# A change to a kernel

A Trainium2 kernel in raw Bass. Each change is traced through the code before it is run; then its result is given, and at the end why.

## The inputs

The reference program's inputs, by name, type and shape:

~~~text
L0_attn_x: float32 [2, 1024, 128]
L0_attn_Wq: float32 [128, 128]
L0_attn_Wk: float32 [8, 128]
L0_attn_Wv: float32 [8, 128]
L0_ffn_router_w: float32 [8, 128]
L0_ffn_router_b: float32 [8]
L0_ffn_gate_w: float32 [8, 128, 256]
L0_ffn_up_w: float32 [8, 128, 256]
L0_ffn_down_w: float32 [8, 256, 128]
L1_attn_Wq: float32 [256, 128]
L1_attn_Wk: float32 [256, 128]
L1_attn_Wv: float32 [1024, 128]
L1_attn_Wo: float32 [128, 1024]
L1_attn_g_weight: float32 [64]
L1_ffn_w_gate: int32 [384, 128]
L1_ffn_w_up: int32 [384, 128]
L1_ffn_w_down: int32 [128, 384]
~~~

## The kernel

This version passes the check below. Parts that the changes do not touch are left out, as marked.

~~~python
from contextlib import ExitStack
import numpy as np
import concourse.bass as bass
from concourse import mybir
F32, F32R, BF16, I32 = mybir.dt.float32, mybir.dt.float32r, mybir.dt.bfloat16, mybir.dt.int32
ALU = mybir.AluOpType
ACT = mybir.ActivationFunctionType
AX = mybir.AxisListType
P = 128
BATCH, SEQ = 2, 1024
TOKENS = BATCH * SEQ
TILES = TOKENS // P
CH = 512
CHUNKS = TOKENS // CH
TPC = CH // P
KT = SEQ // P
# ... lines 17 to 21 left out
HG = 4
GROUPS = H0 // HG
UNITS = CHUNKS * GROUPS
HEAD_TILES = 2
ROWS, SLOTS = P // HEAD_TILES, HG // HEAD_TILES
# ... lines 27 to 31 left out
MROW = DH0 * len(PRODUCTS0)
MARKS = 3
KROWS = MROW + MARKS
EXPERTS, DFF0 = 8, 256
# ... lines 36 to 39 left out
DISPATCH_TILES = KT
# ... lines 41 to 50 left out
class Norm:
    def __init__(self, nc, ctx, tag, buf):
        self.nc, self.b = nc, buf
        sem = lambda n: ctx.enter_context(nc.semaphore(f"{tag}_{n}"))
        self.stats, self.moments, self.logv, self.rstd = sem("stats"), sem("moments"), sem("logv"), sem("rstd")
        self.normed, self.turned, self.done, self.low = sem("normed"), sem("turned"), sem("xnT"), sem("low")
# ... lines 57 to 85 left out
    def scalar_rstd(self, act, c):
# ... lines 87 to 89 left out
        nc.scalar.activation(b["logv"][:, s], b["mv"][:, s, 1], ACT.Ln, bias=b["eps"][:, 0:1]).then_inc(self.logv, 1)
# ... lines 91 to 93 left out
    def scalar_rstd_several(self, act, c, n):
# ... lines 95 to 97 left out
        nc.scalar.activation(b["logv"][:, s], b["mv"][:, s, 1], ACT.Ln, bias=b["eps"][:, 0:1]).then_inc(self.logv, n)
# ... lines 99 to 101 left out
    def vector_rstd(self, dve, c, chained):
# ... lines 103 to 105 left out
        value, guess, square = (b["root"][:, n, :] for n in range(3))
# ... lines 107 to 117 left out
        nc.vector.scalar_tensor_tensor(out=b["rstd"][:, s], in0=square, scalar=1.5, in1=guess,
                                       op0=ALU.add, op1=ALU.mult).then_inc(self.rstd, 1)
    def vector_copy(self, dve, c, banks):
        dve.wait_ge(self.turned, c + 1)
        self.nc.vector.tensor_copy(self.b["xnT"][:, CH * c:CH * (c + 1)], banks[c % 2][:, :]).then_inc(self.done, 1)
    def tensor(self, pe, c, banks):
        nc, b = self.nc, self.b
        if c >= 2:
            pe.wait_ge(self.done, c - 1)
        for k in range(TPC):
            t = TPC * c + k
            pe.wait_ge(self.normed, t + 1)
            mm = nc.tensor.transpose(banks[c % 2][:, P * k:P * (k + 1)], self.row(t), b["ident"][:])
        mm.then_inc(self.turned, 1)
    def scalar_copy(self, act, c, banks):
        act.wait_ge(self.turned, c + 1)
        self.nc.scalar.activation(self.b["xnT"][:, CH * c:CH * (c + 1)], banks[c % 2][:, :],
                                  ACT.Copy).then_inc(self.done, 1)
    def scalar_high(self, act, c, bank, parts):
        act.wait_ge(self.turned, c + 1)
        self.nc.scalar.activation(parts[:, 0, CH * c:CH * (c + 1)], bank[:, :], ACT.Copy).then_inc(self.done, 1)
    def vector_low(self, dve, c, bank, parts):
        cols = slice(CH * c, CH * (c + 1))
        dve.wait_ge(self.done, c + 1)
        self.nc.vector.tensor_tensor(parts[:, 1, cols], bank[:, :], parts[:, 0, cols].bitcast(F32),
                                     ALU.subtract).then_inc(self.low, 1)
class Router:
    PARTS = (range(0, CHUNKS // 2), range(CHUNKS // 2, CHUNKS))
    LOGITS, SPOTS, COUNTS = 0, P, 2 * P
    def __init__(self, nc, sem, sb, xnT, norm, gates, spot):
        self.nc, self.xnT, self.norm = nc, xnT, norm
        self.gates, self.spot = gates, spot
        self.weights, self.bias = sb("rw_sb", [P, EXPERTS]), sb("rb_sb", [P, EXPERTS])
        self.rank = sb("rank", [P, EXPERTS])
        self.small = {n: sb(f"router_{n}", [P, TILES, EXPERTS]) for n in ("logit", "prob", "rest", "mark")}
        self.narrow = {n: sb(f"router_{n}", [P, TILES]) for n in ("max", "sum", "inv", "p1", "p2", "first")}
        self.sel = sb("router_sel", [P, 2, TILES, EXPERTS])
        self.chosen = sb("router_chosen", [P, DISPATCH_TILES, EXPERTS], BF16)
        self.picked = sb("router_picked", [P, 2, DISPATCH_TILES, EXPERTS])
        self.slot = sb("router_slot", [P, DISPATCH_TILES, EXPERTS])
        self.over, self.ahead = sb("router_over", [P, EXPERTS, DISPATCH_TILES]), sb("router_ahead", [P, EXPERTS, EXPERTS])
        self.tiles_of, self.start = sb("router_tiles", [P, EXPERTS]), sb("router_start", [P, EXPERTS])
        self.begun = sb("router_begun", [P, SLOT_TILES, EXPERTS - 1])
        self.owner, self.count = sb("router_owner", [P, 2, SLOT_TILES + 1], I32), sb("router_count", [P, SLOT_TILES])
        self.row = sb("router_row", [P, 2, DISPATCH_TILES])
# ... lines 163 to 168 stand in the diff
            sem(f"s_r_{n}") for n in ("chosen", "counts", "spot", "owner"))
        self.steps = 0
    def part_tiles(self, part):
        return slice(TPC * self.PARTS[part][0], TPC * (self.PARTS[part][-1] + 1))
    def gpsimd_constants(self, pool, tri, ident):
        nc = self.nc
        for e in range(EXPERTS):
            nc.gpsimd.memset(self.rank[:, e:e + 1], float(EXPERTS - e)).then_inc(self.s_rank, 1)
        nc.gpsimd.memset(self.ahead_rows[:, :, :], 0.0).then_inc(self.s_rank, 1)
        pool.wait_ge(self.s_rank, EXPERTS + 1)
        for e in range(1, EXPERTS):
            nc.gpsimd.memset(self.ahead_rows[:, e, 0:e], float(P)).then_inc(self.s_rank, 1)
        nc.gpsimd.iota(self.rows[:, :], [[P, SLOT_TILES]], base=0, channel_multiplier=0,
                       allow_small_or_imprecise_dtypes=True).then_inc(self.s_rank, 1)
        nc.gpsimd.memset(self.every[:, :], 1.0).then_inc(self.s_rank, 1)
        nc.gpsimd.tensor_tensor(self.before[:, :], tri[:, :], ident[:, :], ALU.subtract).then_inc(self.s_rank, 1)
        pool.wait_ge(self.s_rank, 2 * EXPERTS + 3)
    def tensor(self, pe, part, c, bank):
        pe.wait_ge(self.s_loaded, 32)
        pe.wait_ge(self.norm.done, c + 1)
        for t in range(TPC * c, TPC * (c + 1)):
            at = EXPERTS * (t - self.part_tiles(part).start)
            mm = self.nc.tensor.matmul(bank[:, at:at + EXPERTS], self.xnT[:, P * t:P * (t + 1)], self.weights[:],
                                       start=True, stop=True)
        mm.then_inc(self.s_logit, 1)
    def tensor_counts(self, pe, part, bank):
        pe.wait_ge(self.s_rank, 2 * EXPERTS + 3)
        pe.wait_ge(self.s_chosen, part + 1)
        count = DISPATCH_TILES * EXPERTS
        flat = self.chosen[:, :, :].rearrange("p t e -> p (t e)")
        self.nc.tensor.matmul(bank[:, self.SPOTS:self.SPOTS + count], self.before[:], flat, start=True, stop=False)
        for j in range(1, DISPATCH_TILES):
            self.nc.tensor.matmul(bank[:, self.SPOTS + EXPERTS * j:self.SPOTS + count], self.every[:],
                                  flat[:, 0:count - EXPERTS * j], start=False, stop=(j == DISPATCH_TILES - 1))
        for t in range(DISPATCH_TILES):
            mm = self.nc.tensor.matmul(bank[:, self.COUNTS:self.COUNTS + EXPERTS], self.every[:], self.chosen[:, t, :],
                                       start=(t == 0), stop=(t == DISPATCH_TILES - 1))
        mm.then_inc(self.s_counts, 1)
    def scalar_exp(self, act, part):
        s = self.part_tiles(part)
        act.wait_ge(self.s_shift, part + 1)
        self.nc.scalar.activation(self.small["prob"][:, s, :], self.small["logit"][:, s, :], ACT.Exp).then_inc(self.s_prob, 1)
    def chained(self, dve, instruction):
        self.steps += 1
        instruction.then_inc(self.s_route, 1)
        dve.wait_ge(self.s_route, self.steps)
    def views(self, part):
        s = self.part_tiles(part)
        count = s.stop - s.start
        wide = lambda name: self.narrow[name][:, s].unsqueeze(2).to_broadcast([P, count, EXPERTS])
        per_tile = lambda tile: tile[:].unsqueeze(1).to_broadcast([P, count, EXPERTS])
# ... lines 220 to 233 stand in the diff
        self.chained(dve, v.tensor_reduce(narrow["first"], small["mark"], axis=AX.X, op=ALU.max))
        self.chained(dve, v.tensor_tensor(small["sel1"], small["mark"], wide("first"), ALU.is_equal))
    def vector_second(self, dve, part):
        v = self.nc.vector
        small, narrow, wide, per_tile = self.views(part)
        self.chained(dve, v.scalar_tensor_tensor(out=small["rest"], in0=small["sel1"], scalar=BELOW, in1=small["logit"],
                                                 op0=ALU.mult, op1=ALU.add))
        self.chained(dve, v.tensor_reduce(narrow["p2"], small["rest"], axis=AX.X, op=ALU.max))
        self.chained(dve, v.tensor_tensor(small["mark"], small["rest"], wide("p2"), ALU.is_equal))
        self.chained(dve, v.tensor_tensor(small["mark"], small["mark"], per_tile(self.rank), ALU.mult))
        self.chained(dve, v.tensor_reduce(narrow["first"], small["mark"], axis=AX.X, op=ALU.max))
        self.chained(dve, v.tensor_tensor(small["sel2"], small["mark"], wide("first"), ALU.is_equal))
        v.tensor_tensor(self.chosen[:, :, :], small["sel1"], small["sel2"], ALU.add).then_inc(self.s_chosen, 1)
    def vector_shift(self, dve, part):
        v = self.nc.vector
        small, narrow, wide, per_tile = self.views(part)
        v.tensor_tensor(small["logit"], small["logit"], wide("max"), ALU.subtract).then_inc(self.s_shift, 1)
    def vector_gates(self, dve, part):
        v = self.nc.vector
        small, narrow, wide, per_tile = self.views(part)
        s = self.part_tiles(part)
        dve.wait_ge(self.s_prob, part + 1)
        self.chained(dve, v.tensor_reduce(narrow["sum"], small["prob"], axis=AX.X, op=ALU.add))
        self.chained(dve, v.reciprocal(narrow["inv"], narrow["sum"]))
        self.chained(dve, v.tensor_tensor(small["prob"], small["prob"], wide("inv"), ALU.mult))
        for j, name in enumerate(("p1", "p2")):
            self.chained(dve, v.tensor_tensor(small["mark"], self.sel[:, j, s, :], small["prob"], ALU.mult))
            self.chained(dve, v.tensor_reduce(narrow[name], small["mark"], axis=AX.X, op=ALU.add))
        self.chained(dve, v.tensor_tensor(narrow["sum"], narrow["p1"], narrow["p2"], ALU.add))
        self.chained(dve, v.reciprocal(narrow["inv"], narrow["sum"]))
        self.chained(dve, v.tensor_tensor(self.gates[:, 0, s], narrow["p1"], narrow["inv"], ALU.mult))
        self.chained(dve, v.tensor_tensor(self.gates[:, 1, s], narrow["p2"], narrow["inv"], ALU.mult))
    def vector_starts(self, dve, part, bank):
        v = self.nc.vector
        count = DISPATCH_TILES
        square = [P, EXPERTS, EXPERTS]
        totals = bank[:, self.COUNTS:self.COUNTS + EXPERTS]
        dve.wait_ge(self.s_counts, part + 1)
        self.chained(dve, v.tensor_tensor(self.over[:, :, :], totals.unsqueeze(2).to_broadcast([P, EXPERTS, count]),
                                          self.rows[:, 0:count].unsqueeze(1).to_broadcast([P, EXPERTS, count]), ALU.is_gt))
        self.chained(dve, v.tensor_reduce(self.tiles_of[:, :], self.over[:, :, :], axis=AX.X, op=ALU.add))
        self.chained(dve, v.tensor_tensor(self.ahead[:, :, :], self.tiles_of[:, :].unsqueeze(1).to_broadcast(square),
                                          self.ahead_rows[:, :, :], ALU.mult))
        self.chained(dve, v.tensor_reduce(self.start[:, :], self.ahead[:, :, :], axis=AX.X, op=ALU.add))
    def vector_spots(self, dve, part, bank):
        v = self.nc.vector
        s = self.part_tiles(part)
        count = DISPATCH_TILES
# ... lines 282 to 288 left out
        dve.wait_ge(self.s_spot, part + 1)
    def vector_owners(self, dve, part):
# ... lines 291 to 295 left out
        v.tensor_copy(self.owner[0:1, part, 0:SLOT_TILES], self.count[0:1, :]).then_inc(self.s_owner, 1)
class Dispatch:
    def __init__(self, nc, norm, x, gates, spot, router, returned, sorted_x, sorted_y, s_scatter, s_stored, s_gather, s_acc):
        self.nc, self.norm, self.x, self.gates, self.spot, self.router = nc, norm, x, gates, spot, router
# ... lines 300 to 304 left out
    def gpsimd_scatter(self, pool, h):
        pool.wait_ge(self.router.s_spot, h + 1)
        pool.wait_ge(self.norm.normed, DISPATCH_TILES * (h + 1))
        for t in range(DISPATCH_TILES):
            for j in range(2):
                self.nc.gpsimd.indirect_dma_start(self.sorted_x[h], self.row(h, t, j), self.norm.row(DISPATCH_TILES * h + t), None).then_inc(self.s_scatter, 16)
# ... lines 311 to 315 left out
    def gpsimd_gather(self, pool, h, tiles):
        self.wait_stored(pool, h)
        if h:
            pool.wait_ge(self.s_acc, 2 * DISPATCH_TILES * h)
# ... lines 320 to 322 left out
    def vector_add(self, dve, h, t):
        tile = DISPATCH_TILES * h + t
        dve.wait_ge(self.s_gather[t // 2], 64 * (h + 1))
        for j in range(2):
            self.nc.vector.scalar_tensor_tensor(out=self.x[:, tile, :], in0=self.returned[:, j, t, :],
                                                scalar=self.gates[:, j, tile:tile + 1], in1=self.x[:, tile, :],
                                                op0=ALU.mult, op1=ALU.add).then_inc(self.s_acc, 1)
# ... lines 330 to 342 left out
class Operands:
    GROUPS = (((0, 2), (2, 8)), ((0, 8),))
    FIRST = 4
# ... lines 346 to 365 left out
    def wait_group(self, engine, c):
        engine.wait_ge(self.s_group[c], OPERAND_COPIES * self.FIRST // 2)
    def groups(self, m):
        return self.GROUPS[self.place(m)[1]]
    def tensor_project(self, pe, m, bank):
        bt, half, c, which = self.place(m)
        first = SEQ * bt + CH * c
# ... lines 373 to 393 left out
    def copy_group(self, queue, m, n, signal, which_products=range(len(PRODUCTS1))):
        _, half, c, which = self.place(m)
        first, last = self.groups(m)[n]
        for i in which_products:
            queue.dma_start(self.arenas[half][DF * i:DF * (i + 1), which, first:last, CH * c:CH * (c + 1)],
                            self.slot(m)[DF * first:DF * last, PRODUCTS1[i][which], :]).then_inc(signal, 16)
# ... lines 400 to 416 left out
class Values:
    TILE_ORDER = (0, 3, 1, 2, 7, 6, 5, 4)
    def __init__(self, nc, sem, tokens, weights, tiles):
        self.nc, self.tokens, self.weights, self.tiles = nc, tokens, weights, tiles
# ... lines 421 to 426 left out
    def tensor(self, pe, n, bank):
        bt, half, kt = self.place(n)
        token, column = SEQ * bt + P * kt, CH * half
        for i, (xp, wp) in enumerate(((0, 0), (0, 1), (1, 0))):
            mm = self.nc.tensor.matmul(bank[:, :], self.tokens[:, xp, token:token + P], self.weights[:, wp, column:column + CH],
                                       start=(i == 0), stop=(i == 2))
        mm.then_inc(self.s_v, 1)
    def vector_copy(self, dve, n, bank):
        dve.wait_ge(self.s_v, n + 1)
        self.nc.vector.tensor_copy(self.tiles[self.place(n)[2]], bank[:, :]).then_inc(self.s_vcopy, 1)
def build(nc, x_in, wq0, wq0_first, wk0, wv0, marks0, rw, rb, gate_w, up_w, down_w, wqk1, wv1, wo1, g1, wg2, wu2, wd2, out):
    ctx = ExitStack()
    with ctx:
        def sb(name, shape, dt=F32):
            return ctx.enter_context(nc.sbuf_tensor(name, shape, dt))
        def sem(name):
            return ctx.enter_context(nc.semaphore(name))
# ... lines 444 to 452 left out
        pair_banks = [ctx.enter_context(nc.psum_tensor(f"pair{i}", [P, 2, CH], F32)) for i in range(2)]
# ... lines 454 to 465 left out
        s_gather = [sem(f"s_e_gather{t}") for t in range(DISPATCH_TILES // 2)]
# ... lines 467 to 478 left out
        norm_banks = [pair_banks[0][:, 0, :], pair_banks[1][:, 0, :]]
# ... lines 480 to 488 left out
        router = Router(nc, sem, sb_first, xnT, norms[1], gates, spot)
# ... lines 490 to 493 left out
        attention0 = first_attention(nc, ctx, sb_first, sem, b, norms, norm_banks, banks, pair_banks, router, expert_weights, dispatch,
# ... lines 495 to 503 left out
        mixture = experts(nc, ctx, sb_first, sem, b, values, tokens, probs, norms, norm_banks, banks, pair_banks, expert_weights, dispatch,
# ... lines 505 to 510 left out
        dense = feed_forward(nc, ctx, sb, sem, b, norms, norm_banks, banks, pair_banks, probs, w_int, w_out, tokens, s_scaled, s_added, s_log, out)
        attention1 = second_attention(nc, ctx, sb, sem, b, norms, norm_banks, banks, pair_banks, operands, probs, work,
# ... lines 513 to 543 left out
def first_attention(nc, ctx, sb, sem, b, norms, norm_banks, banks, pair_banks, router, expert_weights, dispatch,
# ... lines 545 to 547 left out
    q_op = arena[:, :].rearrange("r (u s n) -> r u s n", u=UNITS, s=SLOTS)
# ... lines 549 to 560 left out
    tops = sb("tops", [P, UNITS, TPC, HG])
# ... lines 562 to 567 left out
    norm, next_norm = norms[0], norms[1]
# ... lines 569 to 574 left out
    s_mx, s_red = sem("s_mx"), sem("s_red")
# ... lines 576 to 580 left out
    MAXES = TPC * HG
    EXPS = HG * KT
    NDMA = 16 * HEAD_TILES
    SETS = [(r, n) for r in range(HEAD_TILES) for n in range(len(PRODUCTS0))]
    COPIES = 16 * len(SETS)
# ... lines 586 to 606 stand in the diff
            ring += [("score", EXPS * u + HG * kt + h) for h in range(HG)]
    turn_of = {entry: e for e, entry in enumerate(ring)}
    def ring_bank(kind, n):
        return score_banks[turn_of[kind, n] % len(score_banks)]
    def turn_of_maximum(n):
        u, k = divmod(n - MAXES - EARLY, MAXES)
        return n + max(0, u - 1) + (1 if u >= 1 and k > OUTPUT_AFTER else 0)
    def turn_of_output(u):
        if u >= UNITS - 2:
            return MAXES * UNITS + u
        return turn_of_maximum(MAXES * (u + 2) + EARLY + OUTPUT_AFTER) + 1
    def output_bank(u):
        return banks[2][:, :] if u == UNITS - 1 else pair_banks[turn_of_output(u) % 2][:, 1, :]
    def item(n):
        u, i = divmod(n, MAXES)
# ... lines 622 to 628 left out
    def tensor(pe):
        def project_k(c, bank):
            pe.wait_ge(norm.done, c + 1)
# ... lines 632 to 635 left out
        def project_q(c, bank):
            pe.wait_ge(norm.done, c + 1)
            nc.tensor.matmul(bank[:, :], wq_sb[:], xnT[:, CH * c:CH * (c + 1)],
                             start=True, stop=True).then_inc(s_qproj, 1)
        def project_v(bt, bank):
            pe.wait_ge(norm.done, 2 * bt + 2)
# ... lines 642 to 645 left out
        def maximum(n, half):
            u, t, h = item(n)
            if half == 0:
# ... lines 649 to 652 left out
                pe.wait_ge(s_k, CHUNKS if u >= UNITS // 2 else 2)
                if turn_of_maximum(n) >= 2:
                    pe.wait_ge(s_red, turn_of_maximum(n) - 1)
            first_key = (u // (UNITS // 2)) * SEQ + half * CH
            mm = nc.tensor.matmul(pair_banks[turn_of_maximum(n) % 2][:, half, :], query_rows(u, h, MROW)[:, P * t:P * (t + 1)],
# ... lines 658 to 660 left out
        def wait_for_bank(kind, n):
            turn = turn_of[kind, n] - len(score_banks)
            if turn < 0:
                return
            reader, m = ring[turn]
            if reader == "score":
                pe.wait_ge(s_exp, m + 1)
            elif reader == "negated":
                pe.wait_ge(s_ncopied, m + 1)
            else:
                consumed(MIDDLE[m])
        def scores(u, kt, h):
            n = EXPS * u + HG * kt + h
            wait_for_bank("score", n)
            key = (u // (UNITS // 2)) * SEQ + P * kt
            nc.tensor.matmul(ring_bank("score", n)[:, :], k_op[row_tile(h, KROWS), key:key + P], query_rows(u, h, KROWS),
                             start=True, stop=True).then_inc(s_sc, 1)
        def values(u, kt, half):
            pe.wait_ge(s_exp, u * EXPS + HG * (kt + 1))
            tile = (u // (UNITS // 2)) * KT + kt
# ... lines 681 to 685 left out
            if half:
                mm.then_inc(s_pv, 1)
        def consumed(task):
            name, n = task
            if name == "query":
# ... lines 691 to 696 stand in the diff
                pe.wait_ge(s_v, n + 1)
        def perform(u):
            name, n = MIDDLE[u]
            bank = ring_bank("task", u)
            wait_for_bank("task", u)
            if name == "query":
# ... lines 703 to 708 stand in the diff
                project_v(n, bank)
        def negated(u, bank):
            pe.wait_ge(s_nparts, u + 1)
            for t in range(TPC):
                mm = nc.tensor.transpose(bank[:, :].bitcast(BF16)[0:MARKS * HG, P * t:P * (t + 1)],
                                         neg_parts[:, t, :, :, :].rearrange("p r n s -> p (r n s)"), ident16[:])
            mm.then_inc(s_nt, 1)
        def outputs(u):
            turn = turn_of_output(u)
            pe.wait_ge(s_pvcopy, u + 1)
            pe.wait_ge(s_red, turn - 1)
# ... lines 720 to 722 left out
        def unit(u):
            last = u == UNITS - 1
            def part_of_maximum(kt, n):
                n, half = MAXES * (u + 1) + EARLY + 2 * kt + n // 2, n % 2
                if n < UNITS * MAXES:
                    maximum(n, half)
            def part_of_values(kt, half):
                if kt:
                    if kt == 1 and u and half == 0:
                        pe.wait_ge(s_pvcopy, u)
                    values(u, kt - 1, half)
                elif u:
                    values(u - 1, KT - 1, half)
# ... lines 736 to 742 stand in the diff
                    negated(u + 1, ring_bank("negated", u + 1))
                scores(u, kt, 0)
                part_of_maximum(kt, 0)
# ... lines 746 to 754 stand in the diff
                scores(u, kt, 3)
                part_of_maximum(kt, 3)
# ... lines 757 to 766 stand in the diff
        pe.wait_ge(s_const, 3)
        for c in range(2):
            norm.tensor(pe, c, banks)
        pe.wait_ge(s_w0, 80)
        project_k(0, banks[3])
# ... lines 772 to 778 left out
        for n in range(MAXES + 2):
# ... lines 780 to 783 left out
        for n in range(MAXES + 2, MAXES + EARLY):
# ... lines 785 to 789 left out
        for u in range(UNITS):
            unit(u)
        for half in range(2):
            values(UNITS - 1, KT - 1, half)
        pe.wait_ge(s_red, turn_of_output(UNITS - 2) + 1)
    def tensor_last(pe):
        pe.wait_ge(s_pvcopy, UNITS)
        for t in range(TPC):
            mm = nc.tensor.transpose(output_bank(UNITS - 1)[:, P * t:P * (t + 1)], pv_sb[:, P * t:P * (t + 1)], ident[:])
        mm.then_inc(s_mx, 1)
    def scalar(act):
        def high_k(c, bank):
# ... lines 802 to 804 left out
            nc.scalar.activation(k_high[:], bank[:, :], ACT.Identity, bias=marks[:, 2:3]).then_inc(s_khi, 1)
# ... lines 806 to 835 left out
        def exponentials(u, kt):
            for h in range(HG):
# ... lines 838 to 840 left out
                bank = ring_bank("score", EXPS * u + HG * kt + h)
# ... lines 842 to 853 left out
        def perform(u):
            name, n = MIDDLE[u]
            bank = ring_bank("task", u)
            if name == "query":
                copy_q(n, bank)
            elif name == "turn":
                norm.scalar_copy(act, n, [bank, bank])
            elif name == "key":
                copy_k(n, bank)
            else:
                copy_v(n, bank)
# ... lines 865 to 871 stand in the diff
                exponentials(u, kt)
                if kt == 0 and u:
                    result(u - 1)
                if kt == 2 and u in NORM_UNIT:
                    norm.scalar_rstd(act, NORM_UNIT[u])
                if u == NEXT_RSTD and kt == 2:
                    next_norm.scalar_rstd_several(act, 0, 2)
                if last and kt == NEXT_EXP:
                    router.scalar_exp(act, 0)
                if last and kt == THIRD_RSTD:
                    next_norm.scalar_rstd(act, 2)
# ... lines 883 to 901 left out
        for r, n in SETS[1::2]:
            first = ROWS * r + DH0 * n
            act.dma_start(q_op[first:first + DH0, 0:GROUPS, :, :].rearrange("d u s n -> d (u s n)"),
                          q_parts[ROWS * r:ROWS * (r + 1), 0, PRODUCTS0[n][0], :]).then_inc(s_copied[0], 16)
        negated(0, banks[3])
        for u in range(UNITS):
            unit(u)
        result(UNITS - 1)
    def vector(dve):
        def rest_k(c, bank):
# ... lines 912 to 914 left out
            nc.vector.scalar_tensor_tensor(out=k_rest, in0=k_high[:], scalar=marks[:, 0:1],
                                           in1=bank[:, :], op0=ALU.mult, op1=ALU.add).then_inc(s_krest, 1)
        def operand_k(c):
            dve.wait_ge(s_kmid, c + 1)
            nc.vector.scalar_tensor_tensor(out=k_op[:, CH * c:CH * (c + 1)], in0=k_middle[:], scalar=marks[:, 1:2],
                                           in1=k_rest, op0=ALU.mult, op1=ALU.add).then_inc(s_k, 1)
        def rest_first(s, bank):
            dve.wait_ge(s_fhi, s + 1)
            nc.vector.scalar_tensor_tensor(out=first_rest[s], in0=first_high[:, s, :], scalar=marks[:, 3:4],
                                           in1=bank[:, :], op0=ALU.mult, op1=ALU.add).then_inc(s_frest, 1)
        def operand_first(s):
            dve.wait_ge(s_fmid, s + 1)
            nc.vector.scalar_tensor_tensor(out=q_first[:, s, :], in0=first_middle[:, s, :], scalar=marks[:, 4:5],
                                           in1=first_rest[s], op0=ALU.mult, op1=ALU.add).then_inc(s_first, 1)
# ... lines 929 to 931 left out
        def reduce(n):
            u, t, h = item(n)
            turn = turn_of_maximum(n)
            dve.wait_ge(s_mx, turn + 1)
            nc.vector.tensor_reduce(tops[:, u, t, h:h + 1], pair_banks[turn % 2][:, :, :], axis=AX.XY,
                                    op=ALU.max).then_inc(s_red, 1)
        def divide(u):
            turn = turn_of_output(u)
            bank = output_bank(u).rearrange("p (t h d) -> p t h d", t=TPC, h=HG)
            dve.wait_ge(s_mx, turn + 1)
# ... lines 942 to 945 left out
            nc.vector.tensor_tensor(ratio, bank[:, :, :, 0:DH0],
                                    recip[:, :, :].unsqueeze(3).to_broadcast([P, TPC, HG, DH0]), ALU.mult).then_inc(s_red, 1)
        def add_result(u):
            c, g = divmod(u, GROUPS)
            divide(u)
            dve.wait_ge(s_red, turn_of_output(u) + 1)
            cols = x[:, TPC * c:TPC * (c + 1), g * (HG * DH0):(g + 1) * (HG * DH0)].rearrange("p t (h d) -> p t h d", h=HG)
            nc.vector.tensor_tensor(cols, cols, ratio, ALU.add).then_inc(s_added, 1)
        def step(u):
            for k in range(MAXES):
                n = MAXES * (u + 1) + EARLY + k
                if n < UNITS * MAXES:
                    reduce(n)
                if k == 1 and u in NORM_UNIT:
                    dve.wait_ge(s_x[NORM_UNIT[u]], 16)
                    norm.statistics(dve, NORM_UNIT[u])
                if k == 1 and u in NEXT_STATISTICS:
                    dve.wait_ge(s_added, GROUPS * (NEXT_STATISTICS[u] + 1))
# ... lines 964 to 969 stand in the diff
        for c in range(2):
            norm.normalise(dve, c)
        dve.wait_ge(s_w0, 80)
        rest_k(0, banks[3])
# ... lines 974 to 979 left out
        operand_first(1)
        reduce(0)
        rest_q(0, banks[2])
        for n in range(1, MAXES + EARLY):
# ... lines 984 to 992 stand in the diff
        router.vector_spots(dve, 0, next_logits)
        router.vector_owners(dve, 0)
        dve.wait_ge(s_added, UNITS - GROUPS)
        next_norm.statistics(dve, 2)
        dve.wait_ge(s_added, UNITS - 2)
        add_result(UNITS - 2)
        router.vector_gates(dve, 0)
        next_norm.normalise(dve, 2)
        next_norm.vector_copy(dve, 2, [pair_banks[0][:, 1, :], None])
        add_result(UNITS - 1)
    def gpsimd(pool):
# ... lines 1004 to 1014 left out
        def key_operand(c):
            pool.wait_ge(s_kcopy, c - 1)
            nc.gpsimd.tensor_scalar(k_high[:], k_rest, marks[:, 2:3], None, ALU.add).then_inc(s_khi, 1)
# ... lines 1018 to 1020 left out
            nc.gpsimd.tensor_tensor(k_rest, k_rest, k_middle[:], ALU.add).then_inc(s_krest, 1)
# ... lines 1022 to 1026 left out
            nc.gpsimd.tensor_tensor(k_op[:, CH * c:CH * (c + 1)], k_rest, k_high[:], ALU.add).then_inc(s_k, 1)
        def add_ratio(u):
            c, g = divmod(u, GROUPS)
            pool.wait_ge(s_red, turn_of_output(u) + 1)
# ... lines 1031 to 1033 left out
            nc.gpsimd.tensor_tensor(cols, cols, ratio, ALU.add).then_inc(s_added, 1)
# ... lines 1035 to 1037 left out
        def parts(u):
# ... lines 1039 to 1041 left out
            pool.wait_ge(s_red, turn_of_maximum(MAXES * u + MAXES - 1) + 1)
# ... lines 1043 to 1046 left out
            nc.gpsimd.tensor_tensor(rest, top, view(0), ALU.add).then_inc(s_nrest, 1)
# ... lines 1048 to 1083 left out
        for u in range(UNITS - 1):
# ... lines 1085 to 1090 left out
            if u in NEXT_NORMALISE:
                c = NEXT_NORMALISE[u]
                next_norm.gpsimd_normalise(pool, c, lambda: pool.wait_ge(norm.turned, c + 3))
# ... lines 1094 to 1102 left out
    def sync(sp):
        def copies(c, sets):
            sp.wait_ge(s_qlo, c + 1)
            for r, n in sets:
                first = ROWS * r + DH0 * n
                sp.dma_start(q_op[first:first + DH0, GROUPS * c:GROUPS * (c + 1), :, :].rearrange("d u s n -> d (u s n)"),
                             q_parts[ROWS * r:ROWS * (r + 1), c % 2, PRODUCTS0[n][0], :]).then_inc(s_copied[c], 16)
        def rows(u):
            sp.wait_ge(s_ncopied, u + 1)
            for r in range(HEAD_TILES):
                first, each = ROWS * r + MROW, MARKS * SLOTS
# ... lines 1114 to 1123 left out
        for u in range(1, UNITS):
# ... lines 1125 to 1127 left out
            elif u - 1 in COPY_UNIT:
# ... lines 1129 to 1138 left out
        sp.wait_ge(s_ndma, NDMA * UNITS)
# ... lines 1140 to 1142 left out
def experts(nc, ctx, sb, sem, b, values, tokens, probs, norms, norm_banks, banks, pair_banks, weights, dispatch,
            operands, router, work, s_prod, s_y, s_results, s_wparts, early):
    x, ident = b["x"], b["ident"]
    S = SLOT_TILES
# ... lines 1147 to 1156 left out
    spare_banks = [pair_banks[n][:, 1, :] for n in range(2)]
    route_bank = spare_banks[0]
    norm, next_norm = norms[1], norms[2]
    LOAD_TILES = (3, 6, 7, 7)
    LOAD_STARTS = [sum(LOAD_TILES[:n]) for n in range(len(LOAD_TILES) + 1)]
    s_load = [sem(f"s_e_load{n}") for n in range(len(LOAD_TILES))]
    s_xt, s_xcopy, s_gu, s_silu, s_ht, s_htcopy, s_down = (
        sem(f"s_e_{n}") for n in ("xt", "xcopy", "gu", "silu", "ht", "htcopy", "down"))
# ... lines 1165 to 1171 stand in the diff
    BUILD_BANKS, VALUE_BANKS = (task_bank, spare_banks[0]), (spare_banks[1], down_bank)
    def sync(sp):
        def loads(h):
            sp.wait_ge(dispatch.s_scatter, dispatch.scattered(h))
            for g, signal in enumerate(s_load):
                first, last = LOAD_STARTS[g], LOAD_STARTS[g + 1]
                sp.dma_start(sorted_tiles[h][:, first:last, :],
                             dispatch.sorted_x[h][P * first:P * last, :].rearrange("(s p) d -> p s d", p=P)).then_inc(signal, 16)
# ... lines 1180 to 1189 left out
    def gpsimd(pool):
        dispatch.gpsimd_scatter(pool, 1)
        dispatch.gpsimd_gather(pool, 0, range(DISPATCH_TILES))
        for m in range(4):
            operands.gpsimd_low(pool, m)
    def tensor(pe, last_outputs):
        def turn(n):
            h, s = divmod(n, S)
            group = max(g for g in range(len(LOAD_TILES)) if LOAD_STARTS[g] <= s)
            pe.wait_ge(s_load[group], 16 * (h + 1))
            if n:
                pe.wait_ge(s_xcopy, n)
            nc.tensor.transpose(turn_bank[:, 0:P], sorted_tiles[h][:, s, :], ident[:]).then_inc(s_xt, 1)
# ... lines 1203 to 1223 left out
        def build(m):
            pe.wait_ge(next_norm.low, m // 2 + 1)
            pe.wait_ge(s_wparts, 3)
            if m >= 2:
                pe.wait_ge(operands.s_rest, m - 1)
            operands.tensor_project(pe, m, BUILD_BANKS[m % 2])
        def value(n):
# ... lines 1231 to 1236 stand in the diff
            pe.wait_ge(router.s_owner, h + 1)
            last = min(first + OWNERS, S)
            _, values_of = nc.values_load_multi_w_load_instructions(
# ... lines 1240 to 1251 stand in the diff
                owners += load_owners(h, len(owners) - S * h)
# ... lines 1253 to 1258 stand in the diff
                down(n - 2, owners[n - 2])
            if n + 2 < 2 * S:
# ... lines 1261 to 1266 stand in the diff
                if s in BUILD:
                    build(BUILD[s])
        down(2 * S - 2, owners[2 * S - 2])
        turn_hidden(2 * S - 1)
        down(2 * S - 1, owners[2 * S - 1])
        pe.wait_ge(s_y, 2 * S)
        for n in range(4):
            value(n)
    def scalar(act):
# ... lines 1276 to 1291 left out
        for n in range(2 * S):
# ... lines 1293 to 1298 left out
            if h:
                if s in TURN:
                    next_norm.scalar_high(act, TURN[s], spare_banks[TURN[s]], tokens)
# ... lines 1302 to 1312 left out
        router.scalar_exp(act, 1)
    def vector(dve):
        def slot_copy(n):
            dve.wait_ge(s_xt, n + 1)
            if n >= 3:
                dve.wait_ge(s_gu, n - 2)
            nc.vector.tensor_copy(slot_x[:, n % 3, :], turn_bank[:, 0:P]).then_inc(s_xcopy, 1)
        def product(n):
            dve.wait_ge(s_silu, n + 1)
            if n >= 2:
# ... lines 1323 to 1344 stand in the diff
                    router.vector_shift(dve, 1)
            else:
                if s in ADDS:
                    dispatch.vector_add(dve, 0, ADDS[s])
                if s in STATISTICS:
                    next_norm.statistics(dve, STATISTICS[s])
                if s in ROOTS:
                    next_norm.vector_rstd(dve, ROOTS[s], router.chained)
                if s in NORMALISE:
                    dve.wait_ge(dispatch.s_scatter, dispatch.scattered(0))
                    next_norm.normalise(dve, NORMALISE[s])
                if s in TURN:
                    next_norm.vector_low(dve, TURN[s], spare_banks[TURN[s]], tokens)
# ... lines 1358 to 1360 left out
        for n in range(4):
            values.vector_copy(dve, n, VALUE_BANKS[n % 2])
        router.vector_gates(dve, 1)
    return sync, gpsimd, tensor, scalar, vector
def second_attention(nc, ctx, sb, sem, b, norms, norm_banks, banks, pair_banks, operands, probs, work,
# ... lines 1366 to 1371 left out
    norm, next_norm = norms[2], norms[3]
# ... lines 1373 to 1376 left out
    ITEMS = [(0, 0), (0, 3), (0, 1), (0, 2), (1, 0), (1, 7), (1, 3), (1, 6), (1, 1), (1, 5), (1, 2), (1, 4)]
# ... lines 1378 to 1383 left out
    TASKS = {(0, 0): ("values", 4), (0, 1): ("values", 5), (0, 2): ("values", 6), (0, 3): ("values", 7),
             (1, 1): ("build", 4), (1, 7): ("build", 5), (2, 1): ("build", 6), (2, 7): ("build", 7),
             (3, 0): ("turn", 2), (3, 4): ("turn", 3), (3, 8): ("values", 8), (3, 10): ("values", 9),
# ... lines 1387 to 1547 left out
    def scalar(act):
        def square(g, i):
# ... lines 1550 to 1554 left out
            nc.scalar.activation(probs[:, i % 4, :, q0:CH], pair_banks[i % 2][:, :, q0:CH], ACT.Square,
                                 bias=1.0, scale=0.25).then_inc(s_square, 1)
# ... lines 1557 to 1563 left out
        def result_rstd(q):
# ... lines 1565 to 1567 left out
            nc.scalar.activation(rstd, banks[3][:, :], ACT.Ln, bias=b["eps"][:, 0:1]).then_inc(s_log, 1)
# ... lines 1569 to 1607 left out
    def vector(dve):
# ... lines 1609 to 1629 left out
        def values_copy(n):
            group, kt = n // KT, values.TILE_ORDER[n % KT]
            if group:
                last = max(i for i, (c, k) in enumerate(ITEMS) if k == kt)
                dve.wait_ge(s_sum, N * (GROUP_PAIRS * group - 1) + last + 1)
# ... lines 1635 to 1677 left out
        def add(bt, r, bank, count):
            dve.wait_ge(s_o, count)
            tiles = x[:, KT * bt + 4 * r:KT * bt + 4 * r + 4, :]
            nc.vector.tensor_tensor(tiles, bank[:, :].rearrange("p (t d) -> p t d", t=4), tiles, ALU.add).then_inc(s_added, 1)
# ... lines 1682 to 1696 left out
def feed_forward(nc, ctx, sb, sem, b, norms, norm_banks, banks, pair_banks, probs, w_int, w_out, x_ffn, s_scaled, s_added, s_log, out):
# ... lines 1698 to 1701 left out
    norm = norms[3]
# ... lines 1703 to 1705 left out
    def sync(sp):
        for n, tiles in enumerate(LEAVES):
            sp.wait_ge(s_sum, n + 1)
            sp.dma_start(out_dram[:, tiles, :], x[:, tiles, :]).then_inc(s_out, 16)
        sp.wait_ge(s_out, 16 * len(LEAVES))
    EARLY = 2
    LEAVES = [slice(TPC * c, TPC * (c + 1)) for c in range(CHUNKS - 1)] + [slice(TILES - 4, TILES - 2), slice(TILES - 2, TILES)]
# ... lines 1713 to 1743 left out
    def tensor(pe):
        norm.tensor(pe, 2, [banks[1], None])
        for c in range(EARLY):
            down(pe, c)
        pe.wait_ge(s_added, 4)
        norm.tensor(pe, 3, [None, banks[0]])
        for c in range(EARLY, CHUNKS):
            pe.wait_ge(norm.low, c + 1)
            for j in range(HT):
                gate_up(pe, c, j)
                if j == 0 and c > EARLY:
                    down(pe, c - 1)
        down(pe, CHUNKS - 1)
# ... lines 1757 to 1781 left out
    def vector(dve):
# ... lines 1783 to 1786 left out
        def add(n):
            c = min(n, CHUNKS - 1)
            dve.wait_ge(s_down, n + 1)
            tiles = LEAVES[n]
            first, last = tiles.start - TPC * c, tiles.stop - TPC * c
            nc.vector.tensor_tensor(x[:, tiles, :], down_bank(c, first)[:, P * first:P * last].rearrange("p (t d) -> p t d", d=P),
                                    x[:, tiles, :], ALU.add).then_inc(s_sum, 1)
# ... lines 1794 to 1841 left out
~~~

## The check

Each version is built for the chip and then run in the instruction-level simulator with its race detector on. The run must end, and the outputs must be finite and agree with the reference within bounds. A version can fail by a data race, a semaphore race, a deadlock, NaN or inf, wrong values, a read of memory that it has not written, or a refusal by the build. The simulator fills memory that was never written with NaN and refuses most reads of bytes that still belong to an earlier tile. The race detector takes semaphore waits and drains, with what follows from them, as order. Queue order serves between TensorE's matmuls and transposes, except in the row-tile case below; on another engine it does not order a compute instruction's write after an earlier compute instruction's read, whatever the distance. It also counts as data races, when nothing orders them, two engines on one PSUM bank and 32-partition quadrant, reads included; two matmuls from different row tiles of one tiling mode into one bank and quadrant; and two Pool instructions in which different Q7 cores both read or both write the same 16 partitions, the cores being counted from each operand's start partition. A wait on an engine's compute instruction covers its earlier compute instructions. Most reads of SBUF or PSUM bytes last written under another tensor's name are refused, padding included.

## Change 1, to the kernel above

~~~diff
--- before.py
+++ after.py
@@ -163,6 +163,7 @@
         self.rows, self.ahead_rows = sb("slot_rows", [P, SLOT_TILES]), sb("ahead_rows", [P, EXPERTS, EXPERTS])
         self.before, self.every = sb("before16", [P, P], BF16), sb("every16", [P, P], BF16)
         self.s_loaded = sem("s_router")
+        self.s_biased = sem("s_r_biased")
         self.s_rank, self.s_logit, self.s_shift, self.s_prob, self.s_route = (
             sem(f"s_r_{n}") for n in ("rank", "logit", "shift", "prob", "chain"))
         self.s_chosen, self.s_counts, self.s_spot, self.s_owner = (
@@ -220,14 +221,17 @@
         small = {n: t[:, s, :] for n, t in self.small.items()}
         small["sel1"], small["sel2"] = self.sel[:, 0, s, :], self.sel[:, 1, s, :]
         return small, {n: t[:, s] for n, t in self.narrow.items()}, wide, per_tile
-    def vector_first(self, dve, part, bank):
+    def vector_bias(self, dve, part, c, bank):
+        first = TPC * (c - self.PARTS[part][0])
+        tiles = self.small["logit"][:, TPC * c:TPC * (c + 1), :]
+        dve.wait_ge(self.s_logit, c + 1)
+        dve.wait_ge(self.s_rank, 2 * EXPERTS + 3)
+        self.nc.vector.tensor_tensor(tiles, bank[:, EXPERTS * first:EXPERTS * (first + TPC)].rearrange("p (t e) -> p t e", t=TPC),
+                                     self.bias[:].unsqueeze(1).to_broadcast([P, TPC, EXPERTS]), ALU.add).then_inc(self.s_biased, 1)
+    def vector_first(self, dve, part):
         v = self.nc.vector
         small, narrow, wide, per_tile = self.views(part)
-        count = DISPATCH_TILES
-        dve.wait_ge(self.s_logit, self.PARTS[part][-1] + 1)
-        dve.wait_ge(self.s_rank, 2 * EXPERTS + 3)
-        self.chained(dve, v.tensor_tensor(small["logit"], bank[:, 0:count * EXPERTS].rearrange("p (t e) -> p t e", t=count),
-                                          per_tile(self.bias), ALU.add))
+        dve.wait_ge(self.s_biased, self.PARTS[part][-1] + 1)
         self.chained(dve, v.tensor_reduce(narrow["max"], small["logit"], axis=AX.X, op=ALU.max))
         self.chained(dve, v.tensor_tensor(small["mark"], small["logit"], wide("max"), ALU.is_equal))
         self.chained(dve, v.tensor_tensor(small["mark"], small["mark"], per_tile(self.rank), ALU.mult))
@@ -586,21 +590,24 @@
     EARLY = 8
     FIRST_HEADS = (0, 2, 1, 3)
     ITEM_HEADS = (2, 0, 3, 1)
-    NEXT_STATISTICS, NEXT_RSTD, NEXT_NORMALISE = {9: 0, 10: 1}, 11, {11: 0, 12: 1}
-    NEXT_TURN, NEXT_LOGITS, NEXT_COUNTS, NEXT_EXP = 4, {5: 0, 6: 1}, 0, 0
+    NEXT_STATISTICS, NEXT_RSTD, NEXT_NORMALISE = {8: 0, 9: 1}, 10, {10: 0, 11: 1}
+    NEXT_COUNTS, NEXT_EXP = 5, 0
     THIRD_RSTD, THIRD_TURN = 4, 7
     FIRST_LOAD = 2
     next_logits = pair_banks[1][:, 1, :]
     NORM_UNIT = {0: 2, 1: 3}
     MIDDLE = {0: ("query", 1), 1: ("turn", 2), 2: ("turn", 3), 3: ("query", 2), 4: ("key", 2), 5: ("key", 3),
-              6: ("value", 1), 7: ("query", 3)}
+              6: ("value", 1), 7: ("query", 3), 11: ("next_turn", 0), 12: ("next_turn", 1), 13: ("logits", 0), 14: ("logits", 1)}
+    LAST_TASK_AT = 1
     COPY_UNIT = {1: 1, 4: 2, 8: 3}
     TASK_AT, NEG_AT, OUTPUT_AFTER = 4, 6, 5
     score_banks = (banks[0], banks[1], banks[3])
+    def task_at(u):
+        return LAST_TASK_AT if u == UNITS - 2 else TASK_AT
     ring = []
     for u in range(UNITS):
         for kt in range(KT):
-            if kt == TASK_AT and u in MIDDLE:
+            if u in MIDDLE and kt == task_at(u):
                 ring.append(("task", u))
             if kt == NEG_AT and u + 1 < UNITS:
                 ring.append(("negated", u + 1))
@@ -691,6 +698,10 @@
                 pe.wait_ge(s_qcopy, n)
             elif name == "turn":
                 pe.wait_ge(norm.done, n + 1)
+            elif name == "next_turn":
+                pe.wait_ge(next_norm.done, n + 1)
+            elif name == "logits":
+                pe.wait_ge(router.s_biased, n + 1)
             elif name == "key":
                 pe.wait_ge(s_kcopy, n - 1)
             else:
@@ -703,6 +714,10 @@
                 project_q(n, bank)
             elif name == "turn":
                 norm.tensor(pe, n, [bank, bank])
+            elif name == "next_turn":
+                next_norm.tensor(pe, n, [bank, bank])
+            elif name == "logits":
+                router.tensor(pe, 0, n, bank)
             elif name == "key":
                 project_k(n, bank)
             else:
@@ -736,7 +751,7 @@
             for kt in range(KT):
                 if kt == 0:
                     pe.wait_ge(s_ndma, NDMA * (u + 1))
-                if kt == TASK_AT and u in MIDDLE:
+                if u in MIDDLE and kt == task_at(u):
                     perform(u)
                 if kt == NEG_AT and not last:
                     wait_for_bank("negated", u + 1)
@@ -746,9 +761,8 @@
                 scores(u, kt, 1)
                 part_of_maximum(kt, 1)
                 part_of_values(kt, 0)
-                if u == UNITS - 2 and kt in NEXT_LOGITS:
-                    router.tensor(pe, 0, NEXT_LOGITS[kt], next_logits)
-                if last and kt == NEXT_COUNTS:
+                if u == UNITS - 2 and kt == NEXT_COUNTS:
+                    pe.wait_ge(s_red, turn_of_maximum(MAXES * UNITS - 1) + 1)
                     router.tensor_counts(pe, 0, next_logits)
                 scores(u, kt, 2)
                 part_of_maximum(kt, 2)
@@ -757,10 +771,6 @@
                 part_of_values(kt, 1)
                 if 2 * kt + 1 == OUTPUT_AFTER and u:
                     outputs(u - 1)
-                if u == UNITS - 2 and kt == NEXT_TURN:
-                    pe.wait_ge(s_red, turn_of_maximum(MAXES * UNITS - 1) + 1)
-                    for c in range(2):
-                        next_norm.tensor(pe, c, norm_banks)
                 if last and kt == THIRD_TURN:
                     pe.wait_ge(s_red, turn_of_output(UNITS - 2) + 1)
                     next_norm.tensor(pe, 2, [pair_banks[0][:, 1, :], None])
@@ -865,7 +875,7 @@
         def unit(u):
             last = u == UNITS - 1
             for kt in range(KT):
-                if kt == TASK_AT and u in MIDDLE:
+                if u in MIDDLE and kt == task_at(u) and MIDDLE[u][0] not in ("next_turn", "logits"):
                     perform(u)
                 if kt == NEG_AT and not last:
                     negated(u + 1, ring_bank("negated", u + 1))
@@ -964,6 +974,12 @@
                     next_norm.statistics(dve, NEXT_STATISTICS[u])
                 if k == OUTPUT_AFTER and u:
                     divide(u - 1)
+                if u in MIDDLE and k == 2 * task_at(u) - 1:
+                    name, c = MIDDLE[u]
+                    if name == "next_turn":
+                        next_norm.vector_copy(dve, c, [ring_bank("task", u)] * 2)
+                    if name == "logits":
+                        router.vector_bias(dve, 0, c, ring_bank("task", u))
         for c in range(2):
             dve.wait_ge(s_x[c], 16)
             norm.statistics(dve, c)
@@ -984,9 +1000,7 @@
             reduce(n)
         for u in range(UNITS - 1):
             step(u)
-        for c in range(2):
-            next_norm.vector_copy(dve, c, norm_banks)
-        router.vector_first(dve, 0, next_logits)
+        router.vector_first(dve, 0)
         router.vector_second(dve, 0)
         router.vector_shift(dve, 0)
         router.vector_starts(dve, 0, next_logits)
@@ -1165,7 +1179,7 @@
     LOAD_AFTER = 14
     COPY_AFTER = SLOT_TILES + 17
     OWNERS = 4
-    COUNTS, SPOTS, OWNED = 1, 1, 3
+    TURN3, LOGITS, FIRST, SECOND, COUNTS, STARTS, SPOTS, OWNED = 0, 1, 1, 2, 3, 3, 4, 6
     ADDS = {6: 0, 8: 1, 9: 2, 10: 3, 13: 4, 14: 5, 15: 6, 16: 7}
     STATISTICS, ROOTS, NORMALISE, TURN = {11: 0, 17: 1}, {12: 0, 18: 1}, {13: 0, 19: 1}, {14: 0, 20: 1}
     BUILD = {15: 0, 16: 1, 21: 2, 22: 3}
@@ -1231,6 +1245,7 @@
             if n >= 2:
                 pe.wait_ge(values.s_vcopy, n - 1)
             values.tensor(pe, n, VALUE_BANKS[n % 2])
+        turn(0)
         last_outputs(pe)
         pe.wait_ge(weights.s_loaded, 48 * EXPERTS)
         def load_owners(h, first):
@@ -1240,12 +1255,8 @@
                 router.owner[0:1, h, first:last], engines=[mybir.EngineType.PE], min_val=0, max_val=EXPERTS - 1,
                 skip_runtime_bounds_check_because="an owner counts the true ones of seven comparisons")
             return list(values_of)
-        router.tensor(pe, 1, 2, route_bank)
-        norm.tensor(pe, 3, spare_banks)
-        router.tensor(pe, 1, 3, route_bank)
         owners = load_owners(0, 0)
-        for n in range(2):
-            turn(n)
+        turn(1)
         for n in range(2 * S):
             h, s = divmod(n, S)
             if s % OWNERS == OWNERS - 2 and len(owners) < S * (h + 1):
@@ -1253,6 +1264,8 @@
             if n == S - 1:
                 owners += load_owners(1, 0)
             gate_up(n, owners[n])
+            if n == 0:
+                router.tensor(pe, 1, 2, route_bank)
             if n == COUNTS:
                 router.tensor_counts(pe, 1, route_bank)
             if n >= 2:
@@ -1261,6 +1274,10 @@
                 turn(n + 2)
             if n:
                 turn_hidden(n - 1)
+            if n == TURN3:
+                norm.tensor(pe, 3, spare_banks)
+            if n == LOGITS:
+                router.tensor(pe, 1, 3, route_bank)
             if h:
                 if s in TURN:
                     next_norm.tensor(pe, TURN[s], spare_banks)
@@ -1323,22 +1340,30 @@
                 dve.wait_ge(s_ht, n - 1)
             nc.vector.tensor_tensor(hidden[:, n % 2, :], silu[:, n % 2, :], gate_up_banks[n % 2][:, DFF0:2 * DFF0],
                                     ALU.mult).then_inc(s_prod, 1)
+        slot_copy(0)
         dve.wait_ge(s_results, UNITS)
         norm.statistics(dve, 3)
+        slot_copy(1)
         norm.normalise(dve, 3)
-        norm.vector_copy(dve, 3, spare_banks)
-        for n in range(2):
-            slot_copy(n)
-        router.vector_first(dve, 1, route_bank)
-        router.vector_second(dve, 1)
         for n in range(2 * S):
             h, s = divmod(n, S)
             product(n)
             if n + 2 < 2 * S:
                 slot_copy(n + 2)
             if h == 0:
+                if s == TURN3:
+                    norm.vector_copy(dve, 3, spare_banks)
+                if s == LOGITS:
+                    dve.wait_ge(router.s_logit, 4)
+                    for c in (2, 3):
+                        router.vector_bias(dve, 1, c, route_bank)
+                if s == FIRST:
+                    router.vector_first(dve, 1)
+                if s == SECOND:
+                    router.vector_second(dve, 1)
+                if s == STARTS:
+                    router.vector_starts(dve, 1, route_bank)
                 if s == SPOTS:
-                    router.vector_starts(dve, 1, route_bank)
                     router.vector_spots(dve, 1, route_bank)
                 if s == OWNED:
                     router.vector_owners(dve, 1)
~~~

### Trace

1. The hunks in order.
   - Router gains semaphore `s_biased`.
   - `vector_first` loses the bias add, which moves to a per-chunk `vector_bias`.
   - `NEXT_STATISTICS`, `NEXT_RSTD` and `NEXT_NORMALISE` move one unit earlier. `MIDDLE` gains units 11 to 14 and `task_at` is added. The ring over banks 0, 1, 3 grows by four entries.
   - `consumed` and `perform` on PE gain "next_turn" and "logits".
   - PE runs `tensor_counts(0)` at unit UNITS-2, kt 5. The old turn and logits blocks go.
   - ACT skips the new tasks. DVE consumes them in `step`. The tail of DVE loses its two copies.
   - In `experts`, `turn(0)` precedes `last_outputs`, and the part 1 routing is spread over n = 0..6.

2. Sizes. The new keys 11..14 and `u == UNITS - 2` for the one with `LAST_TASK_AT` fit UNITS = 16, GROUPS = 4, MAXES = 16, EARLY = 8. LOAD_TILES sum to 23, so S = 23.

3. Do the statistics come too early? Step 8 waits `s_added` >= 4, step 9 waits >= 8 at k = 1. The eighth add is `add_ratio(7)`, needing `divide(7)`, which DVE does in step 8 at k = 5. Does Pool reach that add before DVE passes step 9? Its call line is left out. Pool has 15 loop trips and must supply 14 adds, since DVE waits `UNITS - 2` before adding result 14; this fits adding u-1 in trip u. The add then falls in trip 8. ACT's rstd at unit 10 and Pool's normalise at 10 and 11 keep the old relative spacing. PE needs `normed` of chunk 0 in unit 11 and chunk 1 in unit 12, one trip later each.

4. Ring, unit 11. PE at kt 4 calls `wait_for_bank("task", 11)`, so the earlier reader in that bank has finished, then transposes four tiles and increments `turned`. The ring entry three later is score kt 4, h 2, whose wait is `next_norm.done` >= 1. DVE copies at k = 2*4-1 = 7, after reduce n = 199. PE issued maxima k = 0..7 by kt 3, so reduce 7 is available. Between task and h 2, PE issues only maxima k = 8, waiting on reductions DVE has already passed. No cycle. The DVE read also follows ACT's earlier read of the bank through `s_exp` on PE, so no bank conflict arises.

5. xnT columns 0..511 are overwritten at step 11. Their last readers are projections on PE; the last projection task is unit 7. DVE waits `turned`, incremented by a later PE transpose, which covers them. Columns 512..1023 are the same at unit 12.

6. Logits. Unit 13: c = 0, t = 0..3, columns 0..31. Unit 14: c = 1, t = 4..7, columns 32..63. `vector_bias` computes first = 0 and 4, so reads 0:32 and 32:64 of the respective ring bank: the same columns. The operand is one PSUM input and one SBUF input, [P,4,8] each, fp32 into SBUF: legal. The bias is loaded before use, since `s_logit` follows PE's wait on `s_loaded` 32. It also waits `s_rank` 2*8+3; where Pool calls `gpsimd_constants` is not printed, and this wait now falls in step 13. Where the router loads are issued is not printed either.

7. Unit 14 has task_at = 1. The ring builder, PE and DVE all use `task_at(u)`; DVE's k is 1, after reduce n = 249, whose maximum PE issues at kt 0. PE's matmuls at kt 1 need `done` >= 2, reached at step 12. Score kt 1, h 2 waits `s_biased` >= 2. That closes. ACT computes its bank by `ring_bank`, so the longer ring moves both sides.

8. Counts 0 at unit 14, kt 5. The maxima end at n = 255 in kt 3. turn_of_maximum(255) = 255+13+1 = 269, and PE waits `s_red` >= 270. Output 13 has turn 267, odd: the same half-bank `pair_banks[1][:, 1, :]`, and its divide is covered too. Output 14 has turn 270, even, the other pair. PE then waits `s_chosen` 1. DVE must finish step 14 (divide 13, issued on PE at kt 2; reduces to kt 3), then `vector_first` (`s_biased` 2) and `vector_second`, neither waiting on later PE work. So the stall ends.

9. Could any same-engine DVE hazard be opened by unchaining the bias add? Its reader `tensor_reduce` follows `dve.wait_ge(self.s_biased, 2)` for part 0 and 4 for part 1. All increments of `s_biased` are DVE's: 2 then 2. Both reach exactly the waited values. Nothing reads the logit tile before that.

10. Experts' entry. `turn(0)` waits `s_load[0]` 16: scatter 0, from `s_spot` 1, which DVE gives before `add_result(14)`. Nothing printed on that path needs `last_outputs`. Is `turn_bank` free? Its definition is left out. Score banks are free, as `values(15, 7)` waits all `s_exp`; pair banks are covered by `s_red`. Only `banks[2]`, output bank of unit 15, would be exposed; the printed lines do not show that choice. DVE does `slot_copy(0)` after `add_result(15)`.

11. Then PE's `turn(1)` waits `s_xcopy` 1. DVE does statistics 3, `slot_copy(1)`, normalise 3: PE turn 1 needs none of the latter. `gate_up(0)` now precedes the chunk 3 turn. PE's `turn(1)` has already waited on `slot_copy(0)`, which covers DVE's read of output 15, and `last_outputs` waited ACT's copies.

12. Trip n = 0: PE gate_up 0, logits chunk 2 (`done` 3; this also frees route_bank, as that copy read it), turn 2, then `norm.tensor` 3 into `spare_banks[1]`. That bank held counts 0; `normed` 13 by DVE covers its reads. DVE: product 0, slot_copy 2, copy 3. n = 1: PE turn 3, turn_hidden 0, logits chunk 3 at columns 32..63; DVE product 1, slot_copy 3, waits `s_logit` 4, biases both. No circular wait.

13. n = 2: DVE second, `s_chosen` 2. The single `chosen` tile's PE readers of part 0 were waited by `s_counts` 1. n = 3: PE issues gate_up 3, then counts with `s_chosen` 2; DVE's trip 2 needs turn 4 and gate_up 2, both already issued. DVE trip 3 takes product 3 (gate_up 3 precedes counts) and slot_copy 5 (turn 5 follows counts), then starts. Spots at 4, owners at 6, while PE needs owners 1 only at n = 22.

14. Counts clear bits over route_bank with `start`, yet logits there were read before `s_chosen` 2; the Trainium skill's PSUM page says such a clear leaves data intact anyway. Within the bank the spots group has finished before the totals group starts, so no open partial sum is lost.

15. Weighing. No moved wait forms a cycle on the printed lines. The riskiest new access is `turn(0)` ahead of `last_outputs`, partly closed by the final `s_exp` and `s_red` waits; next is the ring reuse of unit 14, closed by `pe.wait_ge(router.s_biased, n + 1)`. The forecast is a pass, with residual doubt over the unseen bank assignment and Pool order.

Verdict before the run: it passes the check (chance of passing: 77 in 100).

### Result

The version passed the check.

## Why change 1 passed

A near version failed with a data race:

~~~text
PsumBankConflict: PSUM bank conflict (core 0): DVE READ(pair0) and the earlier PE WRITE(pair0) both use PSUM bank 5, partitions 0-31, and nothing orders them: the earlier instruction is PE instruction #2274 and engine DVE is only synchronized with PE instructions through #2268.
Prior Instruction I-5352 :  PE Matmult out=[dt.float32@pair0_set+568:[[1024, 128], [1, 8]]] in=[dt.float32@rw_sb_set:[[8, 128], [1, 8]], dt.float32@xnT_set+1920:[[2048, 128], [1, 128]]] start_tensor_calc=True stop_tensor_calc=True tile_size=(128, 128) tile_position=(0, 0)  update:S[s_r_logit]++1
[cut]
~~~

From that version to this one:

~~~diff
--- before.py
+++ after.py
@@ -1355,4 +1355,5 @@
                     norm.vector_copy(dve, 3, spare_banks)
                 if s == LOGITS:
+                    dve.wait_ge(router.s_logit, 4)
                     for c in (2, 3):
                         router.vector_bias(dve, 1, c, route_bank)
~~~

The easiest place to break is `route_bank`, which is `pair_banks[0][:, 1, :]`. PE writes logits chunk 2 there in trip 0 at columns 0 to 31, and chunk 3 in trip 1 at columns 32 to 63. The columns are disjoint, but the stated check counts two engines on one PSUM bank and quadrant as a race, and the PSUM page guards by bank × quadrant too.

Inside `vector_bias`, chunk 2 waits only for `s_logit` 3. That count does not cover chunk 3's matmuls. The added `dve.wait_ge(router.s_logit, 4)` comes before either bias read, so PE has finished both chunks.

The near version lacks only that line. Its message names a PE write at `pair0_set+568`. Since 568 = 512 + 56, this is columns 56 to 63, which is t = 15, the last matmul of chunk 3, and it carries `S[s_r_logit]++1`. The unnamed DVE read is likely the bias of chunk 2.

PE's next write to the bank, `tensor_counts`, waits `s_chosen` 2, which follows both reads. Part 0's logits need no such line. Each chunk has its own ring turn and is guarded by `pe.wait_ge(router.s_biased, n + 1)`. The old kernel's `vector_first` waited for the part's last chunk before its single read.

On a chip. No chip run of this version is shown, and a pass in the simulator leaves that open.

The trace in hindsight. The forecast was right. Step 12 decided it by recording that DVE "waits `s_logit` 4, biases both", but of that wait it asked only about a cycle. It never said that a wait of 3 would let the chunk 2 read meet chunk 3's writes in one bank.

Step 4 is false in "after reduce n = 199": 16·12 + 8 + 7 = 207. Its "PE issues only maxima k = 8" is also false: before score h 2 PE also issues scores h 0 and 1 and the first half of the values for kt 3, which wait on `s_exp`.

Step 10 is false in "pair banks are covered by `s_red`" and "Only `banks[2]`". After waiting `s_red` for the divide of output 14, PE turns chunk 2 into `pair_banks[0][:, 1, :]`, and no `s_red` wait covers DVE's copy of it; `norm.done` 3, which step 12 uses, does.

Steps 3, 6 and 10 rested partly on left-out lines: Pool's add order, where `gpsimd_constants` and the router loads stand, and which bank `turn_bank` is. The pass settles these for the simulator's check only.

To carry over. When one read of a PSUM bank is split into per-chunk reads, check that each read waits for every PE write that can still be in flight to that bank and quadrant, not only for the columns it reads.
